# A change to a kernel

A Trainium2 kernel in raw Bass. Each change is traced through the code before it is run; then its result is given, and at the end why.

## The inputs

The reference program's inputs, by name, type and shape:

~~~text
dense_ctx: float32 [512, 16]
ids: int32 [512, 39]
tbl_0: float32 [12500, 32]
tbl_1: float32 [125000, 32]
tbl_2: float32 [1000, 32]
tbl_3: float32 [12500, 32]
tbl_4: float32 [12500, 32]
tbl_5: float32 [125000, 32]
tbl_6: float32 [1000, 32]
tbl_7: float32 [1250, 32]
tbl_8: float32 [125000, 32]
tbl_9: float32 [1000, 32]
tbl_10: float32 [1250, 32]
tbl_11: float32 [125000, 32]
tbl_12: float32 [12500, 32]
tbl_13: float32 [125000, 32]
tbl_14: float32 [12500, 32]
tbl_15: float32 [1000, 32]
tbl_16: float32 [1250, 32]
tbl_17: float32 [125000, 32]
tbl_18: float32 [1000, 32]
tbl_19: float32 [12500, 32]
tbl_20: float32 [1250, 32]
tbl_21: float32 [12500, 32]
tbl_22: float32 [1250, 32]
tbl_23: float32 [1000, 32]
tbl_24: float32 [1000, 32]
tbl_25: float32 [1000, 32]
tbl_26: float32 [12500, 32]
tbl_27: float32 [1000, 32]
tbl_28: float32 [12500, 32]
tbl_29: float32 [12500, 32]
tbl_30: float32 [1000, 32]
tbl_31: float32 [1000, 32]
tbl_32: float32 [12500, 32]
tbl_33: float32 [1250, 32]
tbl_34: float32 [1250, 32]
tbl_35: float32 [12500, 32]
tbl_36: float32 [12500, 32]
tbl_37: float32 [1000, 32]
tbl_38: float32 [12500, 32]
W_top1: float32 [757, 512]
b_top1: float32 [512]
W_top2: float32 [512, 256]
b_top2: float32 [256]
W_top3: float32 [256, 1]
L0_rec_w: float32 [32, 741, 32]
~~~

## The kernel

This version passes the check below.

~~~python
from contextlib import ExitStack
import numpy as np
import concourse.bass as bass
from concourse import mybir
ALU = mybir.AluOpType
ACT = mybir.ActivationFunctionType
BF16 = mybir.dt.bfloat16
F16 = mybir.dt.float16
F32 = mybir.dt.float32
I32 = mybir.dt.int32
U16 = mybir.dt.uint16
U8 = mybir.dt.uint8
P = 128
F = 39
K = 32
B = 512
NCHUNK = B // P
G = P // K
NBLK = -(-F // G)
NDENSE = 16
H1, H2 = 512, 256
M1, M2 = H1 // P, H2 // P
HALVES = [slice(0, B // 2), slice(B // 2, B)]
TABLE_ROWS = [12500, 125000, 1000, 12500, 12500, 125000, 1000, 1250, 125000, 1000, 1250, 125000, 12500,
              125000, 12500, 1000, 1250, 125000, 1000, 12500, 1250, 12500, 1250, 1000, 1000, 1000, 12500,
              1000, 12500, 12500, 1000, 1000, 12500, 1250, 1250, 12500, 12500, 1000, 12500]
HP = 125
LOOKED = [0, 1, 2, 4]
GATHERED = [J for J in range(NBLK) if J not in LOOKED]
NHOT = len(LOOKED)
SMALL = [f for f in range(F) if TABLE_ROWS[f] == 1000] + [f for f in range(F) if TABLE_ROWS[f] == 1250]
HOT_FIELDS = [SMALL[G * h:G * h + G] for h in range(NHOT)]
NSLICE = [TABLE_ROWS[fields[0]] // HP for fields in HOT_FIELDS]
assert all(TABLE_ROWS[f] == HP * n for fields, n in zip(HOT_FIELDS, NSLICE) for f in fields)
SLICE_BASE = [sum(NSLICE[:h]) for h in range(NHOT)]
ROW_SETS = sorted(set(NSLICE))
HOT_BUFS = 6
_rest = [f for f in range(F) if not any(f in fields for fields in HOT_FIELDS)]
BLOCKS = []
for _J in range(NBLK):
    if _J in LOOKED:
        BLOCKS.append(HOT_FIELDS[LOOKED.index(_J)])
    else:
        BLOCKS.append(_rest[:G])
        _rest = _rest[G:]
assert not _rest
FIELDS_IN = [len(fields) for fields in BLOCKS]
DIAGONAL = [[(0, 1), (0, 2), (1, 3)], [(2, 1), (3, 0), (3, 2)]]
LAST_DIAGONAL = [(2, 0), (0, 1), (1, 2)]
QUADS = []
for _J in range(NBLK):
    QUADS += [(_J, _I, FIELDS_IN[_J]) for _I in range(_J)]
    QUADS.append((_J, _J, 2 if FIELDS_IN[_J] == G else 1))
NQUAD = len(QUADS)
TILE_BASE = [sum(n for _, _, n in QUADS[:q]) for q in range(NQUAD + 1)]
NTILE = TILE_BASE[-1]
FIRST_QUAD = [min(q for q in range(NQUAD) if QUADS[q][0] == J) for J in range(NBLK)]
LAST_QUAD = [max(q for q in range(NQUAD) if QUADS[q][0] == J) for J in range(NBLK)]
W_BASE = [sum(J + 1 for J in range(_J)) for _J in range(NBLK + 1)]
WTILES = W_BASE[NBLK]
TBANKS = 6
XTILES = 12
RUNS, RUN_BANK, RUN_SLOT = [], [], []
for _q in range(NQUAD):
    _n = 2 if FIELDS_IN[QUADS[_q][0]] == G else 3
    for _i in range(0, QUADS[_q][2], _n):
        _k = sum(FIELDS_IN[QUADS[_run[0]][0]] == FIELDS_IN[QUADS[_q][0]] for _run in RUNS)
        RUNS.append((_q, _i, min(_n, QUADS[_q][2] - _i)))
        RUN_BANK.append(_n * (_k % (TBANKS // _n)))
        RUN_SLOT.append(_n * (_k % (XTILES // _n)))
NRUN = len(RUNS)
RUN_OF_TILE = [p for p, (_, _, n) in enumerate(RUNS) for _ in range(n)]
FIRST_TILE = [TILE_BASE[q] + i for q, i, _ in RUNS]
def run_ahead(p, at):
    return max([i + 1 for i in range(p) if at[i] < at[p] + RUNS[p][2] and at[p] < at[i] + RUNS[i][2]], default=0)
ZTILES = P // G
ZM = ZTILES // G
NZ = -(-NTILE // ZTILES)
ROUNDS = [[0, 1], [2, 3], [4]]
SEL_LAG = 2
KEEP_LEAD = {J: 1 if J in (6, 7, 8) else 3 for J in GATHERED}
PACE = 1
Z_LAG = 2
PAUSE = 256
WARM = [2, 2]
def sources(q):
    J, I, n = QUADS[q]
    if I < J:
        return [[(r, c) for c in range(G)] for r in range(n)]
    if FIELDS_IN[J] == G:
        return DIAGONAL
    return [LAST_DIAGONAL]
def source_rows(q, i):
    J, I, n = QUADS[q]
    if I < J:
        return slice(K * i, K * i + K)
    return slice(P // n * i, P // n * i + P // n)
def w_tile(q):
    J, I, _ = QUADS[q]
    return W_BASE[J] + I
def pair_of(a, b):
    i, j = min(a, b), max(a, b)
    return i * (2 * F - i - 1) // 2 + (j - i - 1)
def z_row(t, r):
    return (t // ZTILES) * P + (t % G) * K + (t % ZTILES // G) * G + r
_taken = {(TILE_BASE[q] + i, c) for q in range(NQUAD) for i, tile in enumerate(sources(q)) for _, c in tile}
_free = [z_row(t, c) for t in range(NTILE) for c in range(G) if (t, c) not in _taken]
DENSE_ROWS = []
while len(DENSE_ROWS) < NDENSE // 2:
    _a, _b = _free[:2]
    if _a // P == _b // P:
        DENSE_ROWS.append((min(_a, _b), abs(_a - _b)))
    _free = _free[2 if _a // P == _b // P else 1:]
DENSE_BLOCKS = sorted({first // P for first, _ in DENSE_ROWS})
def plan():
    steps, done = [], 0
    early = [(m, n) for n in range(len(ROUNDS)) for m in range(M1)]
    since = 0
    def sums(upto, exact):
        nonlocal done
        end = TILE_BASE[upto + 1] if upto >= 0 else 0
        while done < end and (exact or end - done >= G - done % G):
            n = min(G - done % G, end - done)
            steps.append(("sums", done, n))
            done += n
            if done % ZTILES == 0 or done == NTILE:
                steps.append(("z", (done - 1) // ZTILES, sum(s[0] == "sums" for s in steps)))
    def there(zb):
        names = [s[:2] for s in steps]
        return ("z", zb) in names and sum(s[0] == "quad" for s in names[names.index(("z", zb)):]) > Z_LAG
    steps += [("ids", 0), ("lower", 0), ("ids", 1), ("hot", 0, 0, 8), ("look", 0, 0, 3), ("lower", 1), ("ids", 2),
              ("look", 0, 3, 8), ("keep", 0), ("lower", 2), ("ids", 3), ("hot", 1, 0, 8), ("look", 1, 0, 8),
              ("lower", 3), ("keep", 1), ("hot", 2, 0, 8), ("look", 2, 0, 8), ("keep", 2), ("hot", 3, 0, 4),
              ("quad", 0), ("look", 3, 0, 2), ("hot", 3, 4, 6), ("quad", 1), ("look", 3, 2, 4), ("hot", 3, 6, 8),
              ("quad", 2), ("look", 3, 4, 6), ("hot", 3, 8, 10), ("quad", 3), ("look", 3, 6, 10), ("keep", 4),
              ("keep", 3)]
    sums(1, True)
    for q in range(4, NQUAD):
        J = QUADS[q][0]
        steps.append(("quad", q))
        since += 1
        for T in GATHERED[1:]:
            if q == FIRST_QUAD[T] - KEEP_LEAD[T]:
                steps.append(("keep", T))
        if early and since >= PACE and all(there(zb) for zb in ROUNDS[early[0][1]]):
            steps.append(("early", *early.pop(0)))
            since = 0
        sums(q - SEL_LAG, False)
        sums(q - SEL_LAG - 1, True)
    sums(NQUAD - 2, True)
    steps += [("early", *e) for e in early]
    sums(NQUAD - 1, True)
    return steps
PLAN = plan()
TURNS = [s[1] for s in PLAN if s[0] == "keep"]
SUMS = [s for s in PLAN if s[0] == "sums"]
EARLY = [s[1:] for s in PLAN if s[0] == "early"]
SUMS_THROUGH = [next(i + 1 for i, s in enumerate(SUMS) if s[1] + s[2] >= FIRST_TILE[p] + RUNS[p][2])
                for p in range(NRUN)]
assert sorted(TURNS) == list(range(NBLK))
assert [T for T in TURNS if T in LOOKED] == LOOKED and [T for T in TURNS if T in GATHERED] == GATHERED
def turns(J):
    return TURNS.index(J) + 1
def lay_out_weights(w, W_top1):
    wst = np.zeros((G, K, WTILES, G, K), w.dtype)
    w1 = np.zeros((NZ * P, H1), W_top1.dtype)
    for q, (J, I, n) in enumerate(QUADS):
        for i, tile in enumerate(sources(q)):
            for src, c in tile:
                a, b = BLOCKS[J][src], BLOCKS[I][c]
                block = w[:, pair_of(a, b), :]
                wst[src, :, w_tile(q), c, :] = block if a > b else block.T
                w1[z_row(TILE_BASE[q] + i, c)] = W_top1[pair_of(a, b)]
    for i, (first, step) in enumerate(DENSE_ROWS):
        w1[first:first + step + 1:step] = W_top1[F * (F - 1) // 2 + 2 * i:][:2]
    return wst.reshape(P, WTILES * P), w1
def dlrm_tower(nc, tables, hot_tables, ids, hot_ids, dense_t, wst, w1, w2, columns, y):
    with ExitStack() as ctx:
        def sb(name, shape, dt=F32):
            return ctx.enter_context(nc.sbuf_tensor(name, shape, dt))
        def sem(name):
            return ctx.enter_context(nc.semaphore(name))
        ids_sb = sb("ids_sb", [P, NCHUNK * F], I32)
        ident = sb("ident", [P, P])
        sel = sb("sel", [P, ZM, K])
        gathered = {J: sb(f"gathered{J}", [P, NCHUNK, P]) for J in GATHERED}
        eT = sb("eT", [P, NBLK, B])
        w_sb = sb("w_sb", [P, WTILES, P])
        prod = sb("prod", [P, XTILES, B])
        row_int = {n: sb(f"row_int{n}", [P, n], I32) for n in ROW_SETS}
        row_of = {n: sb(f"row_of{n}", [P, n]) for n in ROW_SETS}
        hot_ids_sb = sb("hot_ids_sb", [NHOT * G, B], I32)
        ids16 = sb("ids16", [NHOT * G, B], F16)
        spread = sb("spread", [NHOT * G, NHOT * G, HP], F16)
        ids_half = [sb(f"ids_half{h}", [P, G, B], F16) for h in range(NHOT)]
        tabs = sb("tabs", [P, G * K * sum(NSLICE)])
        tab = [tabs[:, G * K * SLICE_BASE[h]:G * K * (SLICE_BASE[h] + NSLICE[h])].rearrange("p (f c) -> p f c", f=G)
               for h in range(NHOT)]
        upper = [tab[h].bitcast(BF16) for h in range(NHOT)]
        bytes_of = [tab[h].bitcast(U8) for h in range(NHOT)]
        lower = [[sb(f"lower{i}_{h}", [P, G, NSLICE[h] * K], BF16) for h in range(NHOT)] for i in range(2)]
        hot = [sb(f"hot{i}", [P, G, B], BF16) for i in range(HOT_BUFS)]
        columns_sb = sb("columns_sb", [P, M1 + 2 * M2])
        b1_sb = columns_sb[:, 0:M1]
        b2_sb = columns_sb[:, M1:M1 + M2]
        w3_sb = columns_sb[:, M1 + M2:]
        w1_sb = sb("w1_sb", [P, NZ, H1])
        w2_sb = sb("w2_sb", [P, M1, H2])
        z_sb = sb("z_sb", [P, NZ, B])
        pause = sb("pause", [P, PAUSE])
        h_early = [tabs[:, M1 * B * i:M1 * B * (i + 1)].rearrange("p (m b) -> p m b", m=M1) for i in range(2)]
        h1_sum = [prod[:, m, :] for m in range(M1)]
        h1_sb = [prod[:, M1 + m, :] for m in range(M1)]
        h2_sb = [prod[:, 2 * M1 + m, :] for m in range(M2)]
        y_sb = prod[:, 2 * M1 + M2, 0:P]
        ps = ctx.enter_context(nc.psum_tensor("ps", [P, 8, B], F32))
        z_ps, side_ps = ps[:, 6, :], ps[:, 7, :]
        look_ps = [[ps[:, bank, :] for bank in banks] for banks in [(0, 1), (2, 3), (0, 1), (6, 7)]]
        ids_ps = [ps[0:HP, bank:bank + G, :] for bank in (0, 4, 4, 4)]
        h1_ps = [[ps[:, bank, of] for bank in banks] for of, banks in zip(HALVES, [(1, 5, 2, 3), (0, 4, 7, 6)])]
        h2_ps = [[ps[:, bank, of] for bank in banks] for of, banks in zip(HALVES, [(1, 5), (2, 3)])]
        y_ps = [ps[2 * K * i:2 * K * i + K + 1, bank, 0:P] for i, bank in enumerate((0, 4))]
        y_rows = [y_sb[2 * K * i:2 * K * i + K + 1, :] for i in range(len(HALVES))]
        ids_in = sem("ids_in")
        hot_ids_in = sem("hot_ids_in")
        tab_in = [sem(f"tab_in{h}") for h in range(NHOT)]
        w_in = [sem(f"w_in{J}") for J in range(NBLK)]
        mlp_in = sem("mlp_in")
        consts_zero = sem("consts_zero")
        consts_made = sem("consts_made")
        pad_zeroed = sem("pad_zeroed")
        warm_zeroed = sem("warm_zeroed")
        rows_numbered = sem("rows_numbered")
        rows_made = sem("rows_made")
        ids16_made = sem("ids16_made")
        spread_made = sem("spread_made")
        ids_spread = sem("ids_spread")
        ids_half_made = sem("ids_half_made")
        lower_made = sem("lower_made")
        hot_made = sem("hot_made")
        hot_used = sem("hot_used")
        rows_in = {J: sem(f"rows_in{J}") for J in GATHERED}
        paused = sem("paused")
        turned = sem("turned")
        eT_made = sem("eT_made")
        t_made = sem("t_made")
        multiplied = sem("multiplied")
        summed = sem("summed")
        z_kept = sem("z_kept")
        dense_in = {zb: sem(f"dense_in{zb}") for zb in DENSE_BLOCKS}
        early_made = sem("early_made")
        early_kept = sem("early_kept")
        early_added = sem("early_added")
        h1_made = sem("h1_made")
        h1_added = sem("h1_added")
        h1_kept = sem("h1_kept")
        h2_made = sem("h2_made")
        h2_kept = sem("h2_kept")
        y_made = sem("y_made")
        y_kept = sem("y_kept")
        y_out = sem("y_out")
        mlp_loads = [(w1_sb[:, :, :], w1.rearrange("(k p) n -> p k n", p=P)),
                     (w2_sb[:, :, :], w2.rearrange("(k p) n -> p k n", p=P)),
                     (columns_sb[:, :], columns)]
        tab_pieces = [(0, 112), (112, HP)]
        hot_block = [(h, c) for h in range(NHOT) for c in range(NSLICE[h])]
        def wait_z(engine, zb):
            engine.wait_ge(z_kept, zb + 1)
            if zb in DENSE_BLOCKS:
                engine.wait_ge(dense_in[zb], 16 * sum(first // P == zb for first, _ in DENSE_ROWS))
        block = ctx.enter_context(nc.Block())
        @block.sync
        def _(sp):
            def load_table(h):
                for a, b in tab_pieces:
                    sp.dma_start(tab[h][a:b, :, :].rearrange("p f c -> p (f c)"),
                                 hot_tables[h][a:b, :]).then_inc(tab_in[h], 16)
            def load_w(J):
                a, b = W_BASE[J], W_BASE[J + 1]
                sp.dma_start(w_sb[:, a:b, :].rearrange("p t c -> p (t c)"),
                             wst[:, P * a:P * b]).then_inc(w_in[J], 16)
            sp.dma_start(ids_sb[:, :], ids).then_inc(ids_in, 16)
            sp.dma_start(hot_ids_sb[:, :], hot_ids).then_inc(hot_ids_in, 16)
            load_table(0)
            load_table(1)
            load_table(2)
            for J in range(3):
                load_w(J)
            load_table(3)
            for J in range(3, NBLK):
                load_w(J)
            for dst, src in mlp_loads:
                sp.dma_start(dst, src).then_inc(mlp_in, 16)
            for step in PLAN:
                if step[0] == "z" and step[1] in DENSE_BLOCKS:
                    sp.wait_ge(z_kept, step[1] + 1)
                    for i, (first, row_step) in enumerate(DENSE_ROWS):
                        if first // P == step[1]:
                            p = first % P
                            sp.dma_start(z_sb[p:p + row_step + 1:row_step, step[1], :],
                                         dense_t[2 * i:2 * i + 2, :]).then_inc(dense_in[step[1]], 16)
            sp.wait_ge(y_kept, len(HALVES))
            sp.dma_start(y.rearrange("(g b) o -> g (b o)", b=P), y_sb[0:P:K, :]).then_inc(y_out, 16)
            sp.wait_ge(y_out, 16)
        @block.gpsimd
        def _(pool):
            pool.memset(ident[:, :], 0.0).then_inc(consts_zero, 1)
            pool.memset(sel[:, :, :], 1.0).then_inc(consts_zero, 1)
            for n in ROW_SETS:
                pool.iota(row_int[n][:, :], pattern=[[1, n]], base=0, channel_multiplier=n).then_inc(rows_numbered, 1)
            pool.wait_ge(consts_zero, 2)
            pool.affine_select(out=ident[:, :], in_=ident[:, :], compare_op=ALU.not_equal, fill=1.0, base=0,
                               pattern=[[-1, P]], channel_multiplier=1).then_inc(consts_made, 1)
            pool.affine_select(out=sel[:, :, :], in_=sel[:, :, :], compare_op=ALU.is_ge, fill=0.0, base=0,
                               pattern=[[P, ZM], [-K, K]], channel_multiplier=1).then_inc(consts_made, 1)
            pool.wait_ge(consts_made, 2)
            pool.affine_select(out=sel[:, :, :], in_=sel[:, :, :], compare_op=ALU.is_ge, fill=0.0, base=K - 1,
                               pattern=[[-P, ZM], [K, K]], channel_multiplier=-1).then_inc(consts_made, 1)
            pool.wait_ge(ids_in, 16)
            fields = [(J, r) for J in GATHERED for r in range(FIELDS_IN[J])]
            pauses = 0
            for J, r in fields:
                f = BLOCKS[J][r]
                for b in range(NCHUNK):
                    pool.indirect_dma_start(
                        gathered[J][:, b, K * r:K * r + K], None, tables[f],
                        bass.IndirectOffsetOnAxis(ap=ids_sb[:, F * b + f:F * b + f + 1], axis=0),
                    ).then_inc(rows_in[J], 16)
                    if pauses:
                        pool.wait_ge(paused, pauses)
                    if (J, r, b) != (*fields[-1], NCHUNK - 1):
                        pool.memset(pause[:, :], 0.0).then_inc(paused, 1)
                        pauses += 1
            for i, (m, n) in enumerate(EARLY):
                if n > 0:
                    pool.wait_ge(early_kept, i + 1)
                    if n > 1:
                        pool.wait_ge(early_added, i - 2 * M1 + 1)
                    pool.tensor_tensor(h_early[0][:, m, :], h_early[0][:, m, :], h_early[1][:, m, :],
                                       ALU.add).then_inc(early_added, 1)
        @block.scalar
        def _(act):
            act.wait_ge(hot_ids_in, 16)
            act.activation(ids16[:, :], hot_ids_sb[:, :], ACT.Copy).then_inc(ids16_made, 1)
            act.wait_ge(rows_numbered, len(ROW_SETS))
            for n in ROW_SETS:
                act.activation(row_of[n][:, :], row_int[n][:, :], ACT.Copy).then_inc(rows_made, 1)
            for step in PLAN:
                if step[0] == "ids":
                    h = step[1]
                    act.wait_ge(ids_spread, h + 1)
                    act.activation(ids_half[h][0:HP, :, :], ids_ps[h], ACT.Copy).then_inc(ids_half_made, 1)
                elif step[0] == "lower":
                    h = step[1]
                    act.wait_ge(tab_in[h], 16 * len(tab_pieces))
                    for i in range(2):
                        act.activation(lower[i][h][0:HP, :, :], bytes_of[h][0:HP, :, 1 - i::4], ACT.Copy,
                                       scale=256.0 if i == 0 else 1.0).then_inc(lower_made, 1)
                elif step[0] == "keep":
                    J = step[1]
                    n = K * FIELDS_IN[J]
                    if J in LOOKED:
                        h = LOOKED.index(J)
                        act.wait_ge(hot_used, SLICE_BASE[h] + NSLICE[h])
                        words = eT[:, J, :]
                        act.activation(words.bitcast(BF16)[:, 1::2], look_ps[h][0], ACT.Copy)
                        act.activation(words.bitcast(U16)[:, 0::2], look_ps[h][1], ACT.Copy).then_inc(eT_made, 1)
                    else:
                        act.wait_ge(turned, GATHERED.index(J) + 1)
                        act.activation(eT[0:n, J, :], side_ps[0:n, :], ACT.Copy).then_inc(eT_made, 1)
                elif step[0] == "z":
                    act.wait_ge(summed, step[2])
                    if step[1] < NZ - 1:
                        act.activation(z_sb[:, step[1], :], z_ps, ACT.Copy).then_inc(z_kept, 1)
                    else:
                        for of in HALVES:
                            act.activation(z_sb[:, step[1], of], z_ps[:, of], ACT.Copy).then_inc(z_kept, 1)
                elif step[0] == "early":
                    m, n = step[1:]
                    i = EARLY.index((m, n))
                    act.wait_ge(early_made, i + 1)
                    if n == 0:
                        act.wait_ge(mlp_in, 16 * len(mlp_loads))
                        act.wait_ge(lower_made, 2 * NHOT)
                        act.wait_ge(hot_used, len(hot_block))
                        act.activation(h_early[0][:, m, :], side_ps, ACT.Identity,
                                       bias=b1_sb[:, m:m + 1]).then_inc(early_kept, 1)
                    else:
                        if n > 1:
                            act.wait_ge(early_added, i - 2 * M1 + 1)
                        act.activation(h_early[1][:, m, :], side_ps, ACT.Copy).then_inc(early_kept, 1)
            for i, of in enumerate(HALVES):
                for m in range(M1):
                    act.wait_ge(h1_added, M1 * i + m + 1)
                    act.activation(h1_sb[m][:, of], h1_sum[m][:, of], ACT.Relu).then_inc(h1_kept, 1)
            for i, of in enumerate(HALVES):
                for m in range(M2):
                    act.wait_ge(h2_made, M2 * i + m + 1)
                    act.activation(h2_sb[m][:, of], h2_ps[i][m], ACT.Relu, bias=b2_sb[:, m:m + 1]).then_inc(h2_kept, 1)
            for i, of in enumerate(HALVES):
                act.wait_ge(y_made, i + 1)
                act.activation(y_rows[i], y_ps[i], ACT.Copy).then_inc(y_kept, 1)
        @block.vector
        def _(dve):
            dve.memset(prod[0:K, 0, :], 0.0).then_inc(warm_zeroed, 1)
            n = K * FIELDS_IN[NBLK - 1]
            dve.memset(eT[n:P, NBLK - 1, :], 0.0).then_inc(pad_zeroed, 1)
            dve.wait_ge(consts_made, 3)
            dve.tensor_copy(spread[:, :, :], ident[0:NHOT * G, 0:NHOT * G].rearrange("p (f o) -> p f o", o=1)
                            .broadcast_to([NHOT * G, NHOT * G, HP])).then_inc(spread_made, 1)
            for step in PLAN:
                if step[0] == "hot":
                    h, c0, c1 = step[1:]
                    if c0 == 0:
                        dve.wait_ge(rows_made, len(ROW_SETS))
                        dve.wait_ge(ids_half_made, h + 1)
                    for c in range(c0, c1):
                        n = SLICE_BASE[h] + c
                        if n >= HOT_BUFS:
                            dve.wait_ge(hot_used, n - HOT_BUFS + 1)
                        dve.tensor_scalar(hot[n % HOT_BUFS][0:HP, :, :], ids_half[h][0:HP, :, :],
                                          row_of[NSLICE[h]][0:HP, c:c + 1], None, ALU.is_equal).then_inc(hot_made, 1)
                elif step[0] == "quad":
                    q = step[1]
                    J, I, _ = QUADS[q]
                    for p in range(NRUN):
                        if RUNS[p][0] != q:
                            continue
                        n = RUNS[p][2]
                        dve.wait_ge(t_made, p + 1)
                        if q == FIRST_QUAD[J]:
                            dve.wait_ge(eT_made, turns(J))
                        if run_ahead(p, RUN_SLOT):
                            dve.wait_ge(summed, SUMS_THROUGH[run_ahead(p, RUN_SLOT) - 1])
                        s, x = RUN_BANK[p], RUN_SLOT[p]
                        dve.tensor_tensor(prod[:, x:x + n, :], ps[:, s:s + n, :],
                                          eT[:, I:I + 1, :].broadcast_to([P, n, B]), ALU.mult).then_inc(multiplied, 1)
            for i, of in enumerate(HALVES):
                for m in range(M1):
                    dve.wait_ge(h1_made, M1 * i + m + 1)
                    if i == 0 and m == 0:
                        dve.wait_ge(early_kept, len(EARLY))
                        dve.wait_ge(early_added, M1 * (len(ROUNDS) - 1))
                        dve.wait_ge(summed, len(SUMS))
                    dve.tensor_tensor(h1_sum[m][:, of], h1_ps[i][m], h_early[0][:, m, of],
                                      ALU.add).then_inc(h1_added, 1)
        @block.tensor
        def _(pe):
            side_used = [(eT_made, turns(LOOKED[-1]))]
            def side_free():
                while side_used:
                    pe.wait_ge(*side_used.pop())
            def keep_warm(bank, n):
                zeros = prod[0:K, 0, :]
                for _ in range(n):
                    pe.matmul(ps[:, bank, 0:B // 2], zeros[:, 0:P], zeros[:, 0:B // 2], start=True, stop=True)
            pe.wait_ge(warm_zeroed, 1)
            keep_warm(2, WARM[0])
            pe.wait_ge(consts_made, 3)
            pe.wait_ge(ids16_made, 1)
            pe.wait_ge(spread_made, 1)
            for step in PLAN:
                if step[0] == "ids":
                    h = step[1]
                    if h > 1:
                        pe.wait_ge(ids_half_made, h)
                    for r in range(G):
                        mm = pe.matmul(ids_ps[h][:, r, :], spread[:, G * h + r, :], ids16[:, :], start=True, stop=True)
                    mm.then_inc(ids_spread, 1)
                    if h == 1:
                        pe.wait_ge(ids_half_made, 1)
                        keep_warm(2, WARM[1])
                elif step[0] == "look":
                    h, c0, c1 = step[1:]
                    if c0 == 0:
                        pe.wait_ge(tab_in[h], 16 * len(tab_pieces))
                        pe.wait_ge(lower_made, 2 * (h + 1))
                        if h == 2:
                            pe.wait_ge(eT_made, turns(LOOKED[0]))
                    for c in range(c0, c1):
                        n = SLICE_BASE[h] + c
                        pe.wait_ge(hot_made, n + 1)
                        first, last = c == 0, c == NSLICE[h] - 1
                        for r in range(G):
                            pe.matmul(look_ps[h][0][K * r:K * r + K, :],
                                      upper[h][0:HP, r, 2 * K * c + 1:2 * K * c + 2 * K:2],
                                      hot[n % HOT_BUFS][0:HP, r, :], start=first, stop=last)
                        for i in range(2):
                            for r in range(G):
                                mm = pe.matmul(look_ps[h][1][K * r:K * r + K, :],
                                               lower[i][h][0:HP, r, K * c:K * c + K],
                                               hot[n % HOT_BUFS][0:HP, r, :],
                                               start=(first and i == 0), stop=(last and i == 1))
                        mm.then_inc(hot_used, 1)
                elif step[0] == "keep" and step[1] in GATHERED:
                    J = step[1]
                    n = K * FIELDS_IN[J]
                    pe.wait_ge(rows_in[J], 16 * FIELDS_IN[J] * NCHUNK)
                    side_free()
                    for b in range(NCHUNK):
                        mm = pe.transpose(side_ps[0:n, P * b:P * b + P], gathered[J][:, b, 0:n], ident[:, :])
                    mm.then_inc(turned, 1)
                    side_used.append((eT_made, turns(J)))
                elif step[0] == "quad":
                    q = step[1]
                    J, I, nt = QUADS[q]
                    if q == FIRST_QUAD[J]:
                        pe.wait_ge(eT_made, turns(J))
                        pe.wait_ge(w_in[J], 16)
                        if J == NBLK - 1:
                            pe.wait_ge(pad_zeroed, 1)
                    if q == 0:
                        pe.wait_ge(ids_half_made, NHOT)
                        pe.wait_ge(eT_made, turns(2))
                    for p in range(NRUN):
                        if RUNS[p][0] != q:
                            continue
                        _, first, n = RUNS[p]
                        if run_ahead(p, RUN_BANK):
                            pe.wait_ge(multiplied, run_ahead(p, RUN_BANK))
                        for i in range(first, first + n):
                            rows = source_rows(q, i)
                            mm = pe.matmul(ps[:, RUN_BANK[p] + i - first, :], w_sb[rows, w_tile(q), :],
                                           eT[rows, J, :], start=True, stop=True)
                        mm.then_inc(t_made, 1)
                elif step[0] == "sums":
                    for t in range(step[1], step[1] + step[2]):
                        p = RUN_OF_TILE[t]
                        u = t % ZTILES
                        if t == step[1] or p != RUN_OF_TILE[t - 1]:
                            pe.wait_ge(multiplied, p + 1)
                        if t == 0:
                            pe.wait_ge(eT_made, turns(4))
                        elif u == 0:
                            pe.wait_ge(z_kept, t // ZTILES)
                        mm = pe.matmul(z_ps[K * (u % G):K * (u % G) + K, :], sel[:, u // G, :],
                                       prod[:, RUN_SLOT[p] + t - FIRST_TILE[p], :],
                                       start=(u < G), stop=(u >= ZTILES - G or t >= NTILE - G))
                    mm.then_inc(summed, 1)
                elif step[0] == "early":
                    m, n = step[1:]
                    side_free()
                    if n == 0:
                        pe.wait_ge(mlp_in, 16 * len(mlp_loads))
                    for zb in ROUNDS[n]:
                        wait_z(pe, zb)
                        mm = pe.matmul(side_ps, w1_sb[:, zb, P * m:P * m + P], z_sb[:, zb, :],
                                       start=(zb == ROUNDS[n][0]), stop=(zb == ROUNDS[n][-1]))
                    mm.then_inc(early_made, 1)
                    side_used.append((early_kept, EARLY.index((m, n)) + 1))
            for i, of in enumerate(HALVES):
                for m in range(M1):
                    if m == 0:
                        pe.wait_ge(z_kept, NZ + i)
                    if i == 0 and m == 0:
                        wait_z(pe, NZ - 1)
                        pe.wait_ge(multiplied, NRUN)
                        side_free()
                    pe.matmul(h1_ps[i][m], w1_sb[:, NZ - 1, P * m:P * m + P], z_sb[:, NZ - 1, of],
                              start=True, stop=True).then_inc(h1_made, 1)
            for i, of in enumerate(HALVES):
                for k in range(M1):
                    pe.wait_ge(h1_kept, M1 * i + k + 1)
                    if k == 0:
                        pe.wait_ge(h1_added, M1 * (i + 1))
                    for m in range(M2):
                        mm = pe.matmul(h2_ps[i][m], w2_sb[:, k, P * m:P * m + P], h1_sb[k][:, of],
                                       start=(k == 0), stop=(k == M1 - 1))
                        if k == M1 - 1:
                            mm.then_inc(h2_made, 1)
            for i, of in enumerate(HALVES):
                for k in range(M2):
                    pe.wait_ge(h2_kept, M2 * i + k + 1)
                    for c in range(2):
                        g = 2 * i + c
                        mm = pe.matmul(ps[K * g:K * g + 1, 4 * i, 0:P], w3_sb[:, k:k + 1],
                                       h2_sb[k][:, P * g:P * g + P], start=(k == 0), stop=(k == M2 - 1))
                mm.then_inc(y_made, 1)
def kernel(**inputs):
    import concourse.bacc as bacc
    from concourse.bass_utils import run_bass_kernel_spmd
    a = {k: np.asarray(v) for k, v in inputs.items()}
    wst, w1 = lay_out_weights(a["L0_rec_w"], a["W_top1"])
    gathered_fields = [f for J in GATHERED for f in BLOCKS[J]]
    arrays = {f"tbl_{f}": np.ascontiguousarray(a[f"tbl_{f}"]) for f in gathered_fields}
    for h, fields in enumerate(HOT_FIELDS):
        arrays[f"hot_{h}"] = np.concatenate([a[f"tbl_{f}"].reshape(HP, -1) for f in fields], axis=1)
    arrays["ids"] = np.ascontiguousarray(a["ids"].reshape(NCHUNK, P, F).transpose(1, 0, 2).reshape(P, -1))
    arrays["hot_ids"] = np.ascontiguousarray(a["ids"].T[[f for fields in HOT_FIELDS for f in fields]])
    arrays["dense_t"] = np.ascontiguousarray(a["dense_ctx"].T)
    arrays["wst"], arrays["w1"] = wst, w1
    arrays["w2"] = np.ascontiguousarray(a["W_top2"])
    arrays["columns"] = np.concatenate(
        [a[n].reshape(-1, P).T for n in ("b_top1", "b_top2", "W_top3")], axis=1)
    nc = bacc.Bacc("TRN2", target_bir_lowering=False, num_devices=1)
    ap = {name: nc.dram_tensor(name, v.shape, mybir.dt.from_np(v.dtype), kind="ExternalInput").ap()
          for name, v in arrays.items()}
    y = nc.dram_tensor("y", (B, 1), F32, kind="ExternalOutput").ap()
    dlrm_tower(nc, {f: ap[f"tbl_{f}"] for f in gathered_fields}, [ap[f"hot_{h}"] for h in range(NHOT)],
               *(ap[n] for n in ("ids", "hot_ids", "dense_t", "wst", "w1", "w2", "columns")), y)
    r = run_bass_kernel_spmd(nc, [arrays], core_ids=[0])
    return r.results[0]["y"]
~~~

## The check

Each version is built for the chip and then run in the instruction-level simulator with its race detector on. The run must end, and the outputs must be finite and agree with the reference within bounds. A version can fail by a data race, a semaphore race, a deadlock, NaN or inf, wrong values, a read of memory that it has not written, or a refusal by the build. The simulator fills memory that was never written with NaN and refuses most reads of bytes that still belong to an earlier tile. The race detector takes semaphore waits and drains, with what follows from them, as order. Queue order serves between TensorE's matmuls and transposes, except in the row-tile case below; on another engine it does not order a compute instruction's write after an earlier compute instruction's read, whatever the distance. It also counts as data races, when nothing orders them, two engines on one PSUM bank and 32-partition quadrant, reads included; two matmuls from different row tiles of one tiling mode into one bank and quadrant; and two Pool instructions in which different Q7 cores both read or both write the same 16 partitions, the cores being counted from each operand's start partition. A wait on an engine's compute instruction covers its earlier compute instructions. Most reads of SBUF or PSUM bytes last written under another tensor's name are refused, padding included.

## Change 1, to the kernel above

~~~diff
--- before.py
+++ after.py
@@ -59,7 +59,7 @@
 W_BASE = [sum(J + 1 for J in range(_J)) for _J in range(NBLK + 1)]
 WTILES = W_BASE[NBLK]
 TBANKS = 6
-XTILES = 12
+XTILES = 16
 RUNS, RUN_BANK, RUN_SLOT = [], [], []
 for _q in range(NQUAD):
     _n = 2 if FIELDS_IN[QUADS[_q][0]] == G else 3
@@ -77,7 +77,8 @@
 ZM = ZTILES // G
 NZ = -(-NTILE // ZTILES)
 ROUNDS = [[0, 1], [2, 3], [4]]
-SEL_LAG = 2
+SEL_LAG = 1
+SUM_TILES = 8
 KEEP_LEAD = {J: 1 if J in (6, 7, 8) else 3 for J in GATHERED}
 PACE = 1
 Z_LAG = 2
@@ -119,8 +120,8 @@
     def sums(upto, exact):
         nonlocal done
         end = TILE_BASE[upto + 1] if upto >= 0 else 0
-        while done < end and (exact or end - done >= G - done % G):
-            n = min(G - done % G, end - done)
+        while done < end and (exact or end - done >= SUM_TILES - done % SUM_TILES):
+            n = min(SUM_TILES - done % SUM_TILES, end - done)
             steps.append(("sums", done, n))
             done += n
             if done % ZTILES == 0 or done == NTILE:
@@ -146,7 +147,7 @@
             steps.append(("early", *early.pop(0)))
             since = 0
         sums(q - SEL_LAG, False)
-        sums(q - SEL_LAG - 1, True)
+        sums(q - SEL_LAG - 3, True)
     sums(NQUAD - 2, True)
     steps += [("early", *e) for e in early]
     sums(NQUAD - 1, True)
~~~

### Trace

1. Hunks.
 - `XTILES` 12→16: the `prod` tensor, `RUN_SLOT`, and the `summed` waits derived from `run_ahead(p, RUN_SLOT)`.
 - `SEL_LAG` 2→1 and new `SUM_TILES = 8`: positions in PLAN only.
 - `sums()` groups by 8 tiles instead of G=4: number and extent of "sums" steps, hence `summed` counts and the "z" counts.
 - Exact flush `q - SEL_LAG - 1` (q-3) becomes `q - SEL_LAG - 3` (q-4).

2. Space. `prod` grows by 4·2048 = 8192 bytes per partition. In bytes: ids_sb 624, ident 512, sel 1024, gathered 6·2048 = 12288, eT 20480, w_sb 55·512 = 28160, prod 32768, row_int and row_of 144, hot_ids 2048, ids16 1024, spread 4000, ids_half 16384, tabs 17408, lower 17408, hot 24576, columns 32, w1 12288, w2 4096, z_sb 12288, pause 1024. The sum is 208576. The Trainium skill's SBUF page gives about 208 KiB usable, so about 4,200 bytes remain; small alignment padding fits. No refusal is seen here.

3. Aliases in `prod`. h1_sum uses slots 0–3, h1_sb 4–7, h2_sb 8–9, y_sb slot 10. The first h1_sum write follows `dve.wait_ge(summed, len(SUMS))`, and SUMS is rebuilt from PLAN. The aliases close.

4. Ring numbers. FIELDS_IN is 4 for J<9 and 3 for J=9 (39 − 16 − 20). Two-tile runs: 36 off-diagonal quads give 72 and 9 diagonals give 9, so 81 runs, p = 0..80, with slot `2*(k % 8)`. Three-tile runs start at p=81 with slot `3*(k % 5)`: 0, 3, 6, 9, 12, ending at 14 at most. All slots are inside 16.

5. First and middle trips. Run 8 takes slot 0 and overlaps run 0, so DVE waits for the sums of run 0. In the middle, before quad q the exact flush has reached quad q-5. With two runs per quad, its last run is at least p-9 for p the first run of q. The PE wait `run_ahead(p, RUN_BANK)` asks for run p-3, whose multiplication needs the sums of run p-11. The second run of the quad needs p-10. Both are already issued. Within one sums step there are at most four two-tile runs, and run r needs r-8, which is in an earlier step. Regular trips progress.

6. Does the changeover to three-tile runs still progress? Run 80 has k=80, and 80 % 8 = 0, so it takes slots 0–1. Run 81 takes slots 0–2. `run_ahead(81, RUN_SLOT)` therefore finds i=80 and returns 81. With 12 slots, 80 % 6 = 2 put run 80 at slot 4, and run 81 waited only for run 79. Now DVE's run 81 waits `summed >= SUMS_THROUGH[80]`, the step that covers tile 161.

7. When is tile 161 summed? TILE_BASE[44]=160, [45]=162, [46]=165, [47]=168. Quad 44 is run 80 (tiles 160–161), quad 45 is run 81, quad 46 is run 82, quad 47 is run 83.
 - After quad 45: `sums(44, False)` has end 162. From 160 the test is 2 >= 8, which fails; the exact flush goes only through quad 41.
 - After quad 46: `sums(45, False)` has end 165, and 5 >= 8 fails; the flush goes through quad 42.
 - After quad 47: `sums(46, False)` has end 168, and 8 >= 8 holds, so the step is ("sums", 160, 8).

 Tile 161 is thus summed only after quad 47, in a step covering runs 80, 81 and 82.

8. Follow PE. At quad 47, run 83 takes banks 0–2, as did run 81 (three-tile banks alternate 0 and 3). `pe.wait_ge(multiplied, run_ahead(p, RUN_BANK))` waits for 82, which is run 81's multiplication. DVE holds run 81 until ("sums", 160, 8) increments `summed`. That step stands behind quad 47 on PE. Even without the bank wait, the step itself would do `pe.wait_ge(multiplied, p + 1)` for runs 81 and 82 before its only `mm.then_inc(summed, 1)`. The cycle is closed twice.

9. Can anything else raise `summed` or `multiplied`? Only that sums increment and DVE's in-order tensor_tensor do. Nothing breaks the cycle.

10. Other places: ZTILES=32 is a multiple of 8, so a step never crosses a z block, and "z" steps still follow `done % ZTILES == 0`. The `z_kept` wait at u == 0 stays valid.

11. Weighing: the space sum, though tight, fits, and the regular ring is sound. The wrap at run 81 stops PE and DVE on every schedule. The forecast is a deadlock at block 9.

Verdict before the run: it deadlocks (chance of passing: 3 in 100).

### Result

The version deadlocked.

~~~text
DeadlockException: Deadlock detected!
simulate(): machine quiescent with 18 timeline(s) still parked — deadlock:
  Core 0: DVE waits for PE, PE waits for DVE.
  Core 0: DVE is stuck at I-1045 (TensorTensor, kernel.py:437): summed (Sem141) is 21 and must be >= 22. PE I-2202 (Matmult, kernel.py:537) would add 1, but comes 13 instructions after I-2185, where PE is stuck; 4 more instructions would add to it.
  Core 0: PE is stuck at I-2185 (Matmult, kernel.py:524): multiplied (Sem140) is 81 and must be >= 82. DVE I-1045 (TensorTensor, kernel.py:437) would add 1, but DVE is stuck at it; 9 more instructions would add to it.
  Core 0: SP is stuck at I-88 (DMACopy, kernel.py:304): y_kept (Sem156) is 0 and must be >= 2. ACT I-711 (Activation, kernel.py:403) would add 1, but comes 22 instructions after I-672, where ACT is stuck; 1 more instruction would add to it.
  Core 0: ACT is stuck at I-672 (EventSemaphore, just before kernel.py:392): early_made (Sem147) is 8 and must be >= 9. PE I-2190 (Matmult, kernel.py:548) would add 1, but comes 4 instructions after I-2185, where PE is stuck; 3 more instructions would add to it.
  Core 0: PL is stuck at I-571 (EventSemaphore, just before kernel.py:340): early_kept (
~~~

## Trying a fix

Steps 6 to 8 found it: run 81 shares slots 0–1 with run 80. DVE at I-1045 needs `summed` 22, the step of tiles 160–167; PE at I-2185, quad 47, needs `multiplied` 82, which is run 81. The three-tile ring must start on slots freed earlier.

~~~diff
--- before.py
+++ after.py
@@ -68,5 +68,5 @@
         RUNS.append((_q, _i, min(_n, QUADS[_q][2] - _i)))
         RUN_BANK.append(_n * (_k % (TBANKS // _n)))
-        RUN_SLOT.append(_n * (_k % (XTILES // _n)))
+        RUN_SLOT.append(_n * ((_k + (_n == 3)) % (XTILES // _n)))
 NRUN = len(RUNS)
 RUN_OF_TILE = [p for p, (_, _, n) in enumerate(RUNS) for _ in range(n)]
~~~

Run 81 moves to slots 3–5 and needs only run 74. Run 85 now meets run 80, but the step (160, 8) precedes quad 48. Runs 86 to 89 need runs 81 to 84, summed by (168, 8) after quad 50; run 90 needs run 85, ended by (176, 8) after quad 53. Slots end at 14 and space is unchanged. The main risk is a fault in the tail that the deadlock hid. Chance of passing: 94 in 100.

The patched version passed the check.

The run confirms that shifting the three-tile slots cures the fault with every hunk of the change kept; nothing is given up. The shift was tested only together with those hunks, and the patched version was not run on a chip. In the forecast, "needs only run 74" omits run 73, which shares slot 3 and is covered by the same wait. "Slots end at 14" holds for three-tile runs; two-tile runs reach slot 15.

## Why change 1 failed

The deciding rule is the code's own arithmetic: PLAN must place the step that frees a run's slots ahead of any PE work that needs that run's product, and that step must not itself consume the product. Before the change, run 82 waited for run 80's step, ("sums", 160, 4), which ends at tile 163 and stands before quad 48.

A chip would hang too: the Trainium skill's debugging-hangs page lists unsatisfiable semaphore waits as a cause of hangs.

The trace in hindsight. Steps 6 to 8 decided it, and they hold: the wrap at run 81, the place of tile 161's step after quad 47, and PE's wait. Recounting the groups gives two steps for tiles 0–7 and nineteen for tiles 8–159, so tile 161's step is number 22. The byte sum of step 2 recounts to 208576; both runs got past the build, so that doubt is settled. Step 5's middle trips are settled as well, since DVE reached run 81, and the patched version passed with that ring and those groups unchanged.

To carry over. When a change enlarges a slot ring or the group that signals its release, check the trip where the run size changes: a wait for an older run must not be met only by a step that also consumes the waiting run's product or stands behind PE work that waits for that product.
